# A change to a kernel

A Trainium2 kernel in raw Bass. Each change is traced through the code before it is run; then its result is given, and at the end why.

## The inputs

From the reference program:

~~~python
kernel_name = 'mk_seq_postln_d1_jaxref_r4_4c2e28'
~~~

The reference program's inputs, by name, type and shape:

~~~text
L0_attn_X: float32 [4, 2048, 256]
L0_attn_Wq: float32 [256, 256]
L0_attn_bq: float32 [256]
L0_attn_Wk: float32 [256, 256]
L0_attn_bk: float32 [256]
L0_attn_Wv: float32 [256, 256]
L0_attn_bv: float32 [256]
L0_ffn_router_w: float32 [256, 16]
L0_ffn_router_bias: float32 [16]
L0_ffn_expert_gate_w: float32 [15, 256, 128]
L0_ffn_expert_up_w: float32 [15, 256, 128]
L0_ffn_expert_down_w: float32 [15, 128, 256]
L0_ffn_conv_w: float32 [128, 256, 3]
L0_ffn_shared_up_w: float32 [256, 128]
L0_ffn_shared_down_w: float32 [128, 256]
~~~

## The kernel

This version passes the check below. Parts that the changes do not touch are left out, as marked.

~~~python
from contextlib import ExitStack
import concourse.bass as bass
from concourse import mybir
ALU = mybir.AluOpType
ACT = mybir.ActivationFunctionType
F32 = mybir.dt.float32
BF16 = mybir.dt.bfloat16
AX_X = mybir.AxisListType.X
ds = bass.ds
P = 128
BATCH, SEQ, D = 4, 2048, 256
HEADS, HD = 16, 16
BLK = 32
NBLK = SEQ // BLK
PAIRS = 1024 // BLK * 8
NH = BATCH * HEADS
HALVES = D // P
CHUNK = 512
CPB = SEQ // CHUNK
NCHUNK = BATCH * CPB
SCALE = 0.25
BIG = 1e9
VW = 32
KT = SEQ // P
UNITS = (KT + 1) * CPB
GRP = NBLK // 2
EXPERTS, INNER, TAPS = 15, 128, 3
EPS_LN, EPS_DEN = 1e-5, 1e-6
def prepare(nc, t, scr):
    with ExitStack() as ctx:
        def sb(name, shape, dt=F32):
            return ctx.enter_context(nc.sbuf_tensor(name, shape, dt))
        def sem(name):
            return ctx.enter_context(nc.semaphore(name))
        XSLOTS = 4
# ... lines 36 to 58 left out
        ps_qk = ctx.enter_context(nc.psum_tensor("ps_qk", [P, 4, CHUNK], F32))
        ps_v = ctx.enter_context(nc.psum_tensor("ps_v", [P, 2, CHUNK], F32))
        ps_m = ctx.enter_context(nc.psum_tensor("ps_m", [P, 2, CHUNK], F32))
        w_in = sem("w_in")
# ... lines 63 to 73 left out
        MU = 16
        LU = 8
        with nc.Block() as block:
            @block.sync
            def _(sp):
                for dst, src in ((wq, t["wq"]), (wk, t["wk"]), (wv, t["wv"]), (bias_qk, t["bias_qk"]),
                                 (bias_head, t["bias_head"]), (bv_row, t["bv"])):
                    sp.dma_start(dst[:], src).then_inc(w_in, 16)
                for k in range(NCHUNK):
                    if k >= XSLOTS:
                        sp.wait_ge(blocks_summed, k - XSLOTS + 1)
                    sp.dma_start(xt[:, k % XSLOTS], t["xt"][k]).then_inc(xt_in[k % XSLOTS], 16)
                sp.wait_ge(blocks_summed, NCHUNK)
                for k in range(XSLOTS):
                    sp.dma_start(xt[:, k], t["xt"][k]).then_inc(xt_in[k], 16)
                sp.wait_ge(m_free, 2 + MU + LU)
                sp.dma_start(scr["low"].rearrange("n q k -> q n k"),
                             lows[:].rearrange("q (n k) -> q n k", n=NH)).then_inc(low_stored, 16)
                sp.wait_ge(low_stored, 16)
                sp.dma_start(low[:], scr["low"].rearrange("n q k -> n (q k)")).then_inc(low_in, 16)
                def store_chunk(b, cc):
                    for u in range(4):
                        sp.wait_ge(p3_done, (b * CPB + cc) * 4 + u + 1 + 2)
                        dst = scr["q"] if u < 2 else scr["k"]
                        sp.dma_start(
                            dst[:, ds(b * D + (u % 2) * P, P), cc * CHUNK:(cc + 1) * CHUNK].rearrange("s p t -> p s t"),
                            parts[:, u]).then_inc(parts_stored[u], 16)
                    sp.wait_ge(v_packed, (b * CPB + cc + 1) * 2 + 2)
                    sp.dma_start(
                        scr["v"][ds(b * HEADS, HEADS), :, cc * 4:cc * 4 + 4].rearrange("h p t d -> p h (t d)"),
                        vs[:, cc % 2].rearrange("p h t d -> p h (t d)")).then_inc(v_stored[cc % 2], 16)
                with sp.Fori(0, BATCH - 1) as b:
                    for cc in range(CPB):
                        store_chunk(b, cc)
                        sp.wait_ge(v_ready, (b * CPB + cc + 1) * 2)
                        sp.dma_start(xt[:, cc], t["xt"][ds(b * CPB + cc + CPB, 1)].rearrange("o p a t -> (o p) a t"))\
                            .then_inc(xt_in[cc], 16)
                for cc in range(CPB):
                    store_chunk(BATCH - 1, cc)
                sp.wait_ge(m_free, 2 + MU + LU + BATCH)
                sp.dma_start(scr["vlow"].rearrange("n m d -> m n d"), vlow[:]).then_inc(out_stored, 16)
                sp.wait_ge(masks_ready, 1)
                sp.dma_start(scr["mask"].rearrange("n q k -> n (q k)"), maskb[:]).then_inc(out_stored, 16)
                sp.dma_start(scr["lowm"].rearrange("n q k -> n (q k)"), low[:]).then_inc(out_stored, 16)
                sp.dma_start(scr["rm"].rearrange("a n t -> n a t"), rm4[:]).then_inc(out_stored, 16)
                sp.wait_ge(out_stored, 16 * 4)
                for u in range(4):
                    sp.wait_ge(parts_stored[u], 16 * (NCHUNK + 1))
                for u in range(2):
                    sp.wait_ge(v_stored[u], 16 * (NCHUNK // 2 + 1))
            @block.gpsimd
            def _(pool):
                pool.sem_inc(p3_done, 2)
                nc.gpsimd.memset(ones_row[:], 1.0).then_inc(rows_set, 1)
                nc.gpsimd.memset(blk_row[:], float(BLK)).then_inc(rows_set, 1)
                nc.gpsimd.memset(vs[:], 0.0).then_inc(v_pad, 1)
                nc.gpsimd.memset(vlow[:], 0.0).then_inc(v_pad, 1)
                pool.wait_ge(v_pad, 2)
                nc.gpsimd.memset(vs[:, :, :, :, HD:HD + 1], 1.0).then_inc(v_pad, 1)
                nc.gpsimd.memset(vlow[:, :, HD:HD + 1], float(BLK)).then_inc(v_pad, 1)
                with pool.Fori(0, NCHUNK) as it:
                    for u in range(4):
                        n = it * 4 + u
                        xs = x32[:, u % 2]
                        pool.wait_ge(x_ready, n + 1 + 4)
                        nc.gpsimd.tensor_tensor(xs, xs, parts[:, u, 0], ALU.subtract).then_inc(r1_done, 1)
                        pool.wait_ge(p2_done, n + 1)
                        nc.gpsimd.tensor_tensor(parts[:, u, 2], xs, parts[:, u, 1], ALU.subtract).then_inc(p3_done, 1)
            @block.scalar
            def _(act):
                act.sem_inc(m_free, 2)
                act.sem_inc(x_ready, 4)
                act.sem_inc(v_packed, 2)
                for u in range(4):
                    act.sem_inc(parts_stored[u], 16)
                for u in range(2):
                    act.sem_inc(v_stored[u], 16)
                act.wait_ge(w_in, 16 * 6)
                nc.scalar.activation(bias_q[:], bias_qk[:, 0], ACT.Copy, scale=SCALE).then_inc(bias_ready, 1)
                act.wait_ge(bias_ready, 1)
                for u in range(MU):
                    act.wait_ge(m_ready, u + 1)
                    for i in range(2):
                        h = (u % 8) * 2 + i
                        last = nc.scalar.activation(qh[:, u // 8, h], ps_m[0:HD, u % 2, i * 256:(i + 1) * 256],
                                                    ACT.Identity, bias=bias_head[:, u // 8, h:h + 1], scale=1.0 / BLK)
                    last.then_inc(m_free, 1)
                for g in range(LU):
                    act.wait_ge(m_ready, MU + g + 1)
                    nc.scalar.activation(lows[:, g * 512:(g + 1) * 512], ps_m[0:NBLK, g % 2], ACT.Copy,
                                         scale=SCALE).then_inc(m_free, 1)
                act.wait_ge(v_pad, 4)
                for b in range(BATCH):
                    act.wait_ge(m_ready, MU + LU + b + 1)
                    nc.scalar.activation(vlow[:, b * HEADS:(b + 1) * HEADS, 0:HD],
                                         ps_m[0:NBLK, b % 2, 0:D].rearrange("p (h d) -> p h d", h=HEADS),
                                         ACT.Copy).then_inc(m_free, 1)
                def second_part(n, u):
                    act.wait_ge(r1_done, n + 1)
                    nc.scalar.activation(parts[:, u, 1], x32[:, u % 2], ACT.Copy).then_inc(p2_done, 1)
                with act.Fori(0, BATCH) as b:
                    for cc in range(CPB):
                        it = b * CPB + cc
                        for u in range(4):
                            n = it * 4 + u
                            act.wait_ge(qk_ready, n + 1)
                            act.wait_ge(parts_stored[u], (it + 1) * 16)
                            act.wait_ge(p3_done, n + 1)
                            bias, scale = (bias_q[:, u:u + 1], SCALE) if u < 2 else (bias_qk[:, 1, u - 2:u - 1], 1.0)
                            nc.scalar.activation(x32[:, u % 2], ps_qk[:, u], ACT.Identity, bias=bias, scale=scale)
                            nc.scalar.activation(parts[:, u, 0], ps_qk[:, u], ACT.Identity, bias=bias, scale=scale).then_inc(x_ready, 1)
                            if u:
                                second_part(n - 1, u - 1)
                        second_part(it * 4 + 3, 3)
                        act.wait_ge(v_stored[cc % 2], (b * 2 + cc // 2 + 1) * 16)
                        for j in range(2):
                            act.wait_ge(v_ready, it * 2 + j + 1)
                            nc.scalar.activation(
                                vs[:, cc % 2, :, 2 * j:2 * j + 2, 0:HD].rearrange("p h j d -> p j h d"),
                                ps_v[:, j].rearrange("p (j h d) -> p j h d", j=2, h=HEADS), ACT.Copy).then_inc(v_packed, 1)
            @block.vector
            def _(dve):
# ... lines 196 to 201 left out
                def step(ins):
                    steps[0] += 1
                    ins.then_inc(sel, 1)
                    dve.wait_ge(sel, steps[0])
# ... lines 206 to 235 left out
                with dve.Fori(0, 23) as j:
                    done = [0]
                    def turn(ins):
                        done[0] += 1
                        ins.then_inc(sel, 1)
                        dve.wait_ge(sel, base + j * per_bit + done[0])
                    turn(nc.vector.tensor_scalar(UJ, UJ, 0.5, None, ALU.mult))
                    turn(nc.vector.tensor_scalar(V, UJ, T, SG, ALU.add, ALU.mult))
# ... lines 244 to 266 left out
            def _(pe):
                pe.wait_ge(w_in, 16 * 6)
                pe.wait_ge(rows_set, 2)
                pe.wait_ge(blocks_summed, NCHUNK)
                for u in range(MU):
                    pe.wait_ge(m_free, u + 1)
                    w = (wq, wk)[u // 8]
                    for i in range(2):
                        h = (u % 8) * 2 + i
                        for a in range(HALVES):
                            last = nc.tensor.matmul(ps_m[0:HD, u % 2, i * 256:(i + 1) * 256], w[:, a, h * HD:(h + 1) * HD],
                                                    xsum[:, a], start=(a == 0), stop=(a == HALVES - 1))
                    last.then_inc(m_ready, 1)
                pe.wait_ge(m_free, 2 + MU)
                for g in range(LU):
                    pe.wait_ge(m_free, MU + g + 1)
                    for i in range(8):
                        b, h = divmod(g * 8 + i, HEADS)
                        last = nc.tensor.matmul(ps_m[0:NBLK, g % 2, i * NBLK:(i + 1) * NBLK],
                                                qh[:, 0, h, b * NBLK:(b + 1) * NBLK], qh[:, 1, h, b * NBLK:(b + 1) * NBLK],
                                                start=True, stop=True)
                    last.then_inc(m_ready, 1)
                for b in range(BATCH):
                    pe.wait_ge(m_free, MU + LU + b + 1)
                    out = ps_m[0:NBLK, b % 2, 0:D]
                    for a in range(HALVES):
                        nc.tensor.matmul(out, xsum[:, a, b * NBLK:(b + 1) * NBLK], wv[:, a], start=(a == 0), stop=False)
                    nc.tensor.matmul(out, blk_row[:], bv_row[:], start=False, stop=True).then_inc(m_ready, 1)
                with pe.Fori(0, BATCH) as b:
                    for cc in range(CPB):
                        it = b * CPB + cc
                        pe.wait_ge(xt_in[cc], (b + 1 + NCHUNK // XSLOTS) * 16)
                        for u in range(4):
                            pe.wait_ge(x_ready, it * 4 + u + 1)
                            w = (wq, wk)[u // 2]
                            for a in range(HALVES):
                                last = nc.tensor.matmul(ps_qk[:, u], w[:, a, (u % 2) * P:(u % 2 + 1) * P], xt[:, cc, a],
                                                        start=(a == 0), stop=(a == HALVES - 1))
                            last.then_inc(qk_ready, 1)
                        for j in range(2):
                            pe.wait_ge(v_packed, it * 2 + j + 1)
                            for i in range(2):
                                out = ps_v[:, j, i * D:(i + 1) * D]
                                tok = slice((2 * j + i) * P, (2 * j + i + 1) * P)
                                for a in range(HALVES):
                                    nc.tensor.matmul(out, xt[:, cc, a, tok], wv[:, a], start=(a == 0), stop=False)
                                last = nc.tensor.matmul(out, ones_row[:], bv_row[:], start=False, stop=True)
                            last.then_inc(v_ready, 1)
def attend(nc, t, scr, att):
    with ExitStack() as ctx:
        def sb(name, shape, dt=F32):
            return ctx.enter_context(nc.sbuf_tensor(name, shape, dt))
        def sem(name):
            return ctx.enter_context(nc.semaphore(name))
        SLOTS = 3
        PTS = 8
        BODY = 6
        TURNS = (NH - 4) // BODY
        HALFK = SEQ // 2
        MASK = slice(2 * GRP, 3 * GRP)
        qa, qb, ka = (sb(n, [P, SLOTS, SEQ], BF16) for n in ("qa", "qb", "ka"))
# ... lines 328 to 330 left out
        mta, mtb = (sb(n, [3 * GRP, NH, NBLK], BF16) for n in ("mta", "mtb"))
# ... lines 332 to 337 left out
        mx = sb("mx", [P, SLOTS, KT, 3])
# ... lines 339 to 346 left out
        s1 = ctx.enter_context(nc.psum_tensor("s1", [P, 2, HALFK], F32))
        s2 = ctx.enter_context(nc.psum_tensor("s2", [P, 2, CHUNK], F32))
        acc = ctx.enter_context(nc.psum_tensor("acc", [P, 2, CHUNK], F32))
        start_in, consts, const2 = sem("start_in"), sem("consts"), sem("const2")
        mt_ready, mt_done = sem("mt_ready"), sem("mt_done")
        head_in = [sem(f"head_in{k}") for k in range(SLOTS)]
        expanded = sem("expanded")
        shifted = sem("shifted")
        s1_ready, s1_free = sem("s1_ready"), sem("s1_free")
        low_copied, full_max, rounded, mb_ready = sem("low_copied"), sem("full_max"), sem("rounded"), sem("mb_ready")
# ... lines 357 to 359 left out
        ROWS = 18
        HEAD_IN = 16 * (ROWS + 4)
        PV_FREE = PTS
        BPOS = (21, 37, 57)
        OWN = 5
        RING = UNITS + CPB
        TILES = 2 * KT
        FIRST = CPB - 1
        def pos(r, nxt):
            return r + (r > OWN) + (sum(x < r for x in BPOS) if nxt else 0)
        def bank2(p):
            return (FIRST + p) % 2
        def place(n, r):
            return (n * UNITS + r) % PTS
        per_unit = [0] * (UNITS + 1)
        per_unit[0] = per_unit[UNITS - 1] = 2
        for q in range(UNITS // 4 - 1):
            if q in (6, 10):
                per_unit[4 * q + 3] += 2
            else:
                early = 2 * (4 * q + 1 in (OWN, *BPOS))
                per_unit[4 * q + 2] += early
                per_unit[4 * q + 3] += 3 - early
                per_unit[4 * q + 4] += 1
        assert sum(per_unit) == 2 * TILES
        def pass1_products(r):
            return list(range(sum(per_unit[:r]), sum(per_unit[:r + 1])))
        def pass1_units(r):
            return [w // 2 for w in pass1_products(r) if w % 2]
        with nc.Block() as block:
            @block.sync
            def _(sp):
                for a in range(4):
                    src = scr["rm"][a].rearrange("n t -> (n t)").unsqueeze(0).to_broadcast([GRP, NH * KT])
                    sp.dma_start(rmx[a * GRP:(a + 1) * GRP], src).then_inc(start_in, 16)
                sp.dma_start(mask_in[:], scr["mask"].rearrange("n q k -> q n k")).then_inc(start_in, 16)
                def load(m, slot):
                    def rows(dst, at, src, part):
                        sp.dma_start(dst[at:at + HD, slot], src[part, ds(m * HD, HD)]).then_inc(head_in[slot], 16)
                    for at, pq, pk in ((0, 0, 0), (16, 0, 1), (32, 1, 0), (48, 1, 1), (96, 0, 2), (112, 2, 0)):
                        rows(qa, at, scr["q"], pq)
                        rows(qb, at, scr["q"], pq)
                        rows(ka, at, scr["k"], pk)
                    one = ds(m, 1)
                    sp.dma_start(v[:, slot, 0:KT], scr["v"][one].rearrange("o p t d -> (o p) t d")).then_inc(head_in[slot], 16)
                    for i in range(2):
                        sp.dma_start(v[i * NBLK:(i + 1) * NBLK, slot, KT + i],
                                     scr["vlow"][one].rearrange("o m d -> (o m) d")).then_inc(head_in[slot], 16)
                    sp.dma_start(lw[0:NBLK, slot], scr["lowm"][one].rearrange("o q k -> (o q) k")).then_inc(head_in[slot], 16)
                def load_after(n, slot):
                    sp.wait_ge(pv_done, n * UNITS + PV_FREE)
                    load(n + 2, slot)
                load(0, 0)
                load(1, 1)
                load(2, 2)
                with sp.Fori(0, TURNS) as i:
                    for h in range(1, BODY + 1):
                        load_after(i * BODY + h, (h + 2) % SLOTS)
                load_after(NH - 3, (NH - 1) % SLOTS)
            @block.gpsimd
            def _(pool):
                nc.gpsimd.memset(ident[:], 0.0).then_inc(consts, 1)
                nc.gpsimd.memset(identf[:], 0.0).then_inc(consts, 1)
                nc.gpsimd.memset(spread[:], 0.0).then_inc(consts, 1)
                nc.gpsimd.memset(onehot[:], 0.0).then_inc(consts, 1)
                pool.wait_ge(consts, 4 + 1)
                def diagonal(ap, pattern):
                    return nc.gpsimd.affine_select(out=ap, in_=ap, compare_op=ALU.not_equal, fill=1.0, base=0,
                                                   pattern=pattern, channel_multiplier=1)
                diagonal(ident[:], [[-1, P]]).then_inc(const2, 1)
                diagonal(identf[:], [[-1, GRP]]).then_inc(const2, 1)
                diagonal(spread[0:NBLK].rearrange("p (b t) -> p b t", t=BLK), [[-1, NBLK], [0, BLK]]).then_inc(const2, 1)
                diagonal(onehot[:].rearrange("p (g b t) -> p g b t", g=2, t=BLK), [[0, 2], [-1, GRP], [0, BLK]]).then_inc(const2, 1)
                def expand(m, slot, half):
                    q, mt = ((qa, mta), (qb, mtb))[half]
                    one = mt[MASK, ds(m, 1)].rearrange("p o b -> p (o b)")
                    nc.gpsimd.tensor_copy(q[MASK, slot].rearrange("p (b t) -> p b t", t=BLK),
                                          one.unsqueeze(2).to_broadcast([GRP, NBLK, BLK])).then_inc(expanded, 1)
                def low_max(m, slot):
                    nc.gpsimd.tensor_copy(mx[:, slot, :, 2], rmx[:, ds(m * KT, KT)]).then_inc(low_copied, 1)
                    pool.wait_ge(low_copied, m + 1)
                def rounding(m, slot, c):
                    k, cols = m * CPB + c + 1, slice(c * 4, c * 4 + 4)
                    pool.wait_ge(full_max, k)
                    nc.gpsimd.tensor_tensor(mb[:, slot, cols], mfull[:, slot, cols], nothing[:], ALU.add).then_inc(rounded, 1)
                    pool.wait_ge(rounded, k)
                    nc.gpsimd.tensor_tensor(md[:, slot, cols], mfull[:, slot, cols], mb[:, slot, cols], ALU.subtract).then_inc(mb_ready, 1)
                def shift(m, slot, c, ring):
                    pool.wait_ge(s2_free, ring + 1 + 2)
                    for q in (qa, qb):
                        part = q[MASK, slot, c * CHUNK:(c + 1) * CHUNK]
                        last = nc.gpsimd.tensor_tensor(part, part, spread[MASK, c * CHUNK:(c + 1) * CHUNK], ALU.subtract)
                    last.then_inc(shifted, 1)
                pool.wait_ge(mt_done, 16)
                pool.wait_ge(const2, 8)
                pool.wait_ge(start_in, 16 * 5)
                for m in range(2):
                    low_max(m, m)
                    for half in range(2):
                        expand(m, m, half)
                    pool.wait_ge(expanded, 2 * m + 2)
                for c in range(CPB - 1):
                    rounding(0, 0, c)
                    shift(0, 0, c, c)
                    pool.wait_ge(shifted, c + 1)
                rounding(0, 0, CPB - 1)
                def step(n, j, more):
                    shift(n, j, CPB - 1, FIRST + n * RING + OWN + 1)
                    pool.wait_ge(shifted, (n + 1) * CPB)
                    for c in range(CPB - 1):
                        rounding(n + 1, (j + 1) % SLOTS, c)
                        shift(n + 1, (j + 1) % SLOTS, c, FIRST + n * RING + BPOS[c] + 2 + c)
                        pool.wait_ge(shifted, (n + 1) * CPB + c + 1)
                        if more and c < 2:
                            pool.wait_ge(pv_done, n * UNITS + PV_FREE)
                            if c == 0:
                                low_max(n + 2, (j + 2) % SLOTS)
                            expand(n + 2, (j + 2) % SLOTS, c)
                            pool.wait_ge(expanded, 2 * (n + 2) + c + 1)
                    rounding(n + 1, (j + 1) % SLOTS, CPB - 1)
                step(0, 0, True)
# ... lines 481 to 487 left out
            def _(act):
                act.sem_inc(s2_free, 2)
                def shift(m, slot, c, ring, bank):
                    act.wait_ge(mb_ready, m * CPB + c + 1)
                    cols = slice(c * 4, c * 4 + 4)
                    nc.scalar.activation(me[:, slot, cols], md[:, slot, cols], ACT.Exp)
                    act.wait_ge(s2_ready, ring + 1)
                    nc.scalar.activation(spread[MASK, c * CHUNK:(c + 1) * CHUNK], s2[MASK, bank],
                                         ACT.Copy).then_inc(s2_free, 1)
                def evacuate(n, c):
                    act.wait_ge(pv_done, PV_FREE + n * UNITS + (c + 1) * (KT + 1))
                    nc.scalar.activation(os_[:, c % 2], acc[:, c % 2], ACT.Copy).then_inc(os_ready, 1)
                def step(n, j, par, nxt, before):
                    for r in range(UNITS):
                        c, k = divmod(r, KT + 1)
                        p = pos(r, nxt)
                        act.wait_ge(s2_ready, FIRST + n * RING + p + 1)
                        act.wait_ge(pv_done, n * UNITS + r + 1)
                        n_cols = CHUNK // 2 if k == KT else CHUNK
                        nc.scalar.activation(pt[:, place(par, r), 0:n_cols], s2[:, bank2(p), 0:n_cols], ACT.Exp).then_inc(s2_free, 1)
                        if r == OWN:
                            shift(n, j, CPB - 1, FIRST + n * RING + p + 1, bank2(p + 1))
                        if nxt and r in BPOS:
                            shift(n + 1, (j + 1) % SLOTS, BPOS.index(r), FIRST + n * RING + p + 1, bank2(p + 1))
                        if k == 5 and c:
                            evacuate(n, c - 1)
                        elif k == 5 and before:
                            evacuate(n - 1, CPB - 1)
                act.wait_ge(const2, 8)
                for c in range(CPB - 1):
                    shift(0, 0, c, c, c % 2)
                step(0, 0, 0, True, False)
                with act.Fori(0, TURNS) as i:
                    for h in range(1, BODY + 1):
                        step(i * BODY + h, h % SLOTS, h, True, True)
                for n in range(NH - 3, NH):
                    step(n, n % SLOTS, n, n < NH - 1, True)
                evacuate(NH - 1, CPB - 1)
            @block.vector
            def _(dve):
                dve.sem_inc(s1_free, 2)
                dve.sem_inc(acc_free, 2)
                nc.vector.memset(lw[MASK], 0.0).then_inc(consts, 1)
                nc.vector.memset(v[NBLK:P, :, KT], 0.0).then_inc(const2, 1)
                nc.vector.memset(v[0:NBLK, :, KT + 1], 0.0).then_inc(const2, 1)
                nc.vector.memset(nothing[:], 0.0).then_inc(const2, 1)
                dve.wait_ge(consts, 5)
                nc.vector.memset(lw[2 * GRP:2 * GRP + 1], -1.0).then_inc(const2, 1)
                for g in range(8):
                    dve.wait_ge(mt_ready, g + 1)
                    bank = s1[:].rearrange("p g (h c) -> p (g h) c", c=CHUNK)[:, g % 4]
                    for q, mt in enumerate((mta, mtb)):
                        nc.vector.tensor_copy(mt[MASK, g * 8:(g + 1) * 8].rearrange("p n b -> p (n b)"),
                                              bank[q * GRP:(q + 1) * GRP]).then_inc(mt_done, 1)
                dve.wait_ge(const2, 8)
                for k in range(SLOTS):
                    nc.vector.tensor_copy(ka[MASK, k], onehot[:])
                for a in range(4):
                    last = nc.vector.tensor_copy(fold[a * GRP:(a + 1) * GRP], identf[:])
                last.then_inc(consts, 1)
                def row_max(m, slot, u):
                    dve.wait_ge(s1_ready, m * TILES + u + 1)
                    nc.vector.reduce_max(mx[:, slot, u // 2, u % 2:u % 2 + 1], s1[:, u % 2], AX_X).then_inc(s1_free, 1)
                    if u % 8 == 7:
                        cols = slice(u // 8 * 4, u // 8 * 4 + 4)
                        dve.wait_ge(s1_free, m * TILES + u + 1 + 2)
                        nc.vector.reduce_max(mfull[:, slot, cols], mx[:, slot, cols], AX_X).then_inc(full_max, 1)
                def normalise(n, slot, c, part):
                    k, cols = n * CPB + c + 1, slice(c * 4, c * 4 + 4)
                    o = acc[:, c % 2, 0:4 * VW].rearrange("p (j d) -> p j d", d=VW)
                    if part == 0:
                        dve.wait_ge(o_ready, k)
                        nc.vector.scalar_tensor_tensor(den[:, 0], me[:, slot, cols], EPS_DEN,
                                                       o[:, :, HD:HD + 1].rearrange("p j d -> p (j d)"), ALU.mult, ALU.add).then_inc(den_done, 1)
                    elif part == 1:
                        dve.wait_ge(den_done, k)
                        nc.vector.reciprocal(den[:, 1], den[:, 0]).then_inc(rec_done, 1)
                    else:
                        dve.wait_ge(rec_done, k)
                        dst = att[:, ds(n, 1), cols].rearrange("p o j d -> p (o j) d")
                        nc.vector.tensor_tensor(dst, o[:, :, 0:HD], den[:, 1].unsqueeze(2).to_broadcast([P, 4, HD]), ALU.mult).then_inc(acc_free, 1)
                def step(n, j, nxt, before):
                    for r in range(UNITS):
                        c, k = divmod(r, KT + 1)
                        if nxt:
                            for u in pass1_units(r):
                                row_max(n + 1, (j + 1) % SLOTS, u)
                        if k in (12, 14, 16) and c:
                            normalise(n, j, c - 1, (k - 12) // 2)
                        elif k in (12, 14, 16) and before:
                            normalise(n - 1, (j - 1) % SLOTS, CPB - 1, (k - 12) // 2)
                for u in range(TILES):
                    row_max(0, 0, u)
                step(0, 0, True, False)
                with dve.Fori(0, TURNS) as i:
                    for h in range(1, BODY + 1):
                        step(i * BODY + h, h % SLOTS, True, True)
                for n in range(NH - 3, NH):
                    step(n, n % SLOTS, n < NH - 1, True)
                for part in range(3):
                    normalise(NH - 1, (NH - 1) % SLOTS, CPB - 1, part)
            @block.tensor
            def _(pe):
# ... lines 591 to 593 left out
                for g in range(8):
                    if g >= 4:
                        pe.wait_ge(mt_done, 2 * (g - 3))
                    bank = s1[:].rearrange("p g (h c) -> p (g h) c", c=CHUNK)[:, g % 4]
                    for i in range(8):
                        last = nc.tensor.matmul(bank[0:NBLK, i * NBLK:(i + 1) * NBLK], mask_in[:, g * 8 + i],
                                                ident[0:NBLK, 0:NBLK], start=True, stop=True)
                    last.then_inc(mt_ready, 1)
                pe.wait_ge(mt_done, 16)
                pe.wait_ge(consts, 6)
                def product1(m, slot, w):
                    u, i = divmod(w, 2)
# ... lines 606 to 628 left out
                def shift(m, slot, c, ring, bank):
                    pe.wait_ge(mb_ready, m * CPB + c + 1)
                    pe.wait_ge(s2_free, ring + 1)
                    for i in range(4):
                        tq = c * 4 + i
                        last = nc.tensor.matmul(s2[MASK, bank, i * P:(i + 1) * P], mb[:, slot, tq:tq + 1].to_broadcast([P, GRP]),
                                                ident[:], start=True, stop=True)
                    last.then_inc(s2_ready, 1)
# ... lines 637 to 650 left out
                def fold_sums(n, c, i):
                    if i == 0:
                        pe.wait_ge(os_ready, n * CPB + c + 1)
                    mm = nc.tensor.matmul(acc[:, c % 2, i * VW:(i + 1) * VW], os_[:, c % 2, i * P:(i + 1) * P], fold[:],
                                          start=True, stop=True)
                    if i == 3:
                        mm.then_inc(o_ready, 1)
                def four_times_v(n, slot, par, q, nxt):
                    for r in range(4 * q, 4 * q + 4):
                        times_v(n, slot, par, r, pos(r, nxt))
                def step(n, j, par, nxt, before, turn=None):
                    if nxt:
                        pe.wait_ge(expanded, 2 * (n + 2))
                        pe.wait_ge(head_in[(j + 1) % SLOTS], turn * HEAD_IN)
                    for r in range(UNITS):
                        c, k = divmod(r, KT + 1)
                        p = pos(r, nxt)
                        tile2(n, j, r, p)
                        if nxt:
                            for w in pass1_products(r):
                                product1(n + 1, (j + 1) % SLOTS, w)
                        if r % 4 == 1:
                            if r > 1:
                                four_times_v(n, j, par, r // 4 - 1, nxt)
                            elif before:
                                four_times_v(n - 1, (j - 1) % SLOTS, par + 1, UNITS // 4 - 1, True)
                        if r == OWN:
                            shift(n, j, CPB - 1, FIRST + n * RING + p + 1, bank2(p + 1))
                        if nxt and r in BPOS:
                            shift(n + 1, (j + 1) % SLOTS, BPOS.index(r), FIRST + n * RING + p + 1, bank2(p + 1))
                        if 8 <= k < 12 and c:
                            fold_sums(n, c - 1, k - 8)
                        elif 8 <= k < 12 and before:
                            fold_sums(n - 1, CPB - 1, k - 8)
                pe.wait_ge(expanded, 2)
                pe.wait_ge(head_in[0], HEAD_IN)
                for w in range(2 * TILES):
# ... lines 688 to 690 left out
                step(0, 0, 0, True, False, 1)
                with pe.Fori(0, TURNS) as i:
                    for h in range(1, BODY + 1):
                        step(i * BODY + h, h % SLOTS, h, True, True, i * (BODY // SLOTS) + (h + 1) // SLOTS + 1)
                for n in range(NH - 3, NH):
                    step(n, n % SLOTS, n, n < NH - 1, True, (n + 1) // SLOTS + 1)
                four_times_v(NH - 1, (NH - 1) % SLOTS, NH - 1, UNITS // 4 - 1, False)
                for i in range(4):
                    fold_sums(NH - 1, CPB - 1, i)
def ffn(nc, t, att, out):
    with ExitStack() as ctx:
        def sb(name, shape, dt=F32):
            return ctx.enter_context(nc.sbuf_tensor(name, shape, dt))
        def sem(name):
            return ctx.enter_context(nc.semaphore(name))
        TJ = CHUNK // P
        ITEMS = EXPERTS + 1
        RING = ITEMS + 2
        TURN_AFTER, ROUTE_AFTER = 8, 10
        gate_w = sb("gate_w", [P, EXPERTS, HALVES, INNER])
        up_w = sb("up_w", [P, EXPERTS, HALVES, INNER])
        down_w = sb("down_w", [INNER, EXPERTS, D])
        conv_w = sb("conv_w", [P, TAPS, HALVES, INNER])
        sup_w = sb("sup_w", [P, HALVES, INNER])
        sdown_w = sb("sdown_w", [INNER, D])
        router_w = sb("router_w", [P, HALVES, HEADS])
        router_b = sb("router_b", [1, HEADS])
        ones = sb("ones", [1, P])
        eps = sb("eps", [P, 1])
        zero = sb("zero", [P, HALVES, TAPS - 1])
# ... lines 721 to 731 left out
        top = sb("top", [P, TJ, 8])
        col = sb("col", [P, 4, TJ])
        carrier = sb("carrier", [P, 1])
        sg = sb("sg", [P, 2, CHUNK])
        hh = sb("hh", [P, 2, CHUNK])
        ysum = sb("ysum", [P, TJ, D])
        y = sb("y", [P, 2, TJ, D])
        gu = ctx.enter_context(nc.psum_tensor("gu", [P, 2, 2, CHUNK], F32))
        yd = ctx.enter_context(nc.psum_tensor("yd", [P, 2, TJ, D], F32))
        w_in, consts = sem("ffn_w_in"), sem("ffn_consts")
        x_in = [sem(f"x_in{k}") for k in range(2)]
        y_out = [sem(f"y_out{k}") for k in range(2)]
        seq = sem("seq")
        gu_ready = sem("gu_ready")
        silu_done, h_ready, yd_ready, yd_free = (sem(n) for n in ("silu_done", "h_ready", "yd_ready", "yd_free"))
        var1, std1, var2, std2 = (sem(n) for n in ("var1", "std1", "var2", "std2"))
        x1_ready, xt_ready, logit_ready, exp_done = (sem(n) for n in ("x1_ready", "xt_ready", "logit_ready", "exp_done"))
        y_ready = sem("y_ready")
        def place(e):
            return e + (e > TURN_AFTER) + (e > ROUTE_AFTER)
        TURN, ROUTE = place(TURN_AFTER) + 1, place(ROUTE_AFTER) + 1
        FIRST = 2
        FRONT, TAIL = 16, 3
        PER = FRONT + TAIL
        with nc.Block() as block:
            @block.sync
            def _(sp):
                for dst, name in ((router_w, "router"), (router_b, "router_bias"), (gate_w, "gate"), (up_w, "up"),
                                  (down_w, "down"), (conv_w, "conv"), (sup_w, "shared_up"), (sdown_w, "shared_down")):
                    sp.dma_start(dst[:], t[name]).then_inc(w_in, 16)
                def tokens(ap, ch):
                    return ap[ds(ch * CHUNK, CHUNK)].rearrange("(j p) d -> p j d", p=P)
                def load(ch, s):
                    sp.dma_start(xin[:, s], tokens(t["x"], ch)).then_inc(x_in[s], 16)
                def store(ch, s):
                    sp.wait_ge(y_ready, ch + 1)
                    sp.dma_start(tokens(out, ch), y[:, s]).then_inc(y_out[s], 16)
                load(0, 0)
                load(1, 1)
                with sp.Fori(0, BATCH - 1) as b:
                    for cc in range(CPB):
                        store(b * CPB + cc, cc % 2)
                        load(b * CPB + cc + 2, cc % 2)
                for cc in range(CPB):
                    store(NCHUNK - CPB + cc, cc % 2)
                    if cc < 2:
                        load(NCHUNK - CPB + cc + 2, cc % 2)
                for s in range(2):
                    sp.wait_ge(y_out[s], 16 * (NCHUNK // 2 + 1))
            @block.gpsimd
            def _(pool):
                nc.gpsimd.memset(identity[:], 0.0).then_inc(consts, 1)
                nc.gpsimd.memset(ones[:], 1.0).then_inc(consts, 1)
                nc.gpsimd.memset(eps[:], EPS_LN).then_inc(consts, 1)
                nc.gpsimd.memset(zero[:], 0.0).then_inc(consts, 1)
                pool.wait_ge(consts, 4)
                nc.gpsimd.affine_select(out=identity[:], in_=identity[:], compare_op=ALU.not_equal, fill=1.0, base=0,
                                        pattern=[[-1, P]], channel_multiplier=1).then_inc(consts, 1)
            @block.scalar
            def _(act):
                for k in range(2):
                    act.sem_inc(y_out[k], 16)
                act.wait_ge(consts, 5)
                def root(var, ready, done, count, s):
                    act.wait_ge(ready, count)
                    nc.scalar.activation(std[:, s], var, ACT.Sqrt, bias=eps[:, 0:1]).then_inc(done, 1)
                def front_ln(ch, s):
                    root(mv[:, 0, :, 1], var1, std1, ch + 1, 0)
                def front_turn(ch, s, first, ring, slot):
                    act.wait_ge(gu_ready, ring + 1)
                    before = zero[:] if first else xT[:, 1 - s, :, CHUNK:CHUNK + TAPS - 1]
                    nc.scalar.activation(xT[:, s, :, 0:TAPS - 1], before, ACT.Copy)
                    nc.scalar.activation(xT[:, s, :, TAPS - 1:], gu[:, slot], ACT.Copy).then_inc(xt_ready, 1)
                def front_exp(ch):
                    act.wait_ge(logit_ready, ch + 1)
                    nc.scalar.activation(prob[:], prob[:], ACT.Exp).then_inc(exp_done, 1)
                def chunk(ch, s, nxt, first_next):
                    for e in range(ITEMS):
                        p = place(e) if nxt else e
                        act.wait_ge(gu_ready, FIRST + ch * RING + p + 1)
                        act.wait_ge(h_ready, ch * ITEMS + e + 1)
                        nc.scalar.activation(sg[:, e % 2], gu[:, p % 2, 0], ACT.Silu).then_inc(silu_done, 1)
                        if nxt and e == 4:
                            front_ln(ch + 1, 1 - s)
                        if nxt and e == TURN_AFTER:
                            front_turn(ch + 1, 1 - s, first_next, FIRST + ch * RING + TURN, TURN % 2)
                        if nxt and e == ROUTE_AFTER:
                            front_exp(ch + 1)
                    root(mv[:, 1, :, 1], var2, std2, ch + 1, 1)
                front_ln(0, 0)
                front_turn(0, 0, True, 0, 0)
                front_exp(0)
                with act.Fori(0, BATCH - 1) as b:
                    for cc in range(CPB):
                        chunk(b * CPB + cc, cc % 2, True, cc == CPB - 1)
                for cc in range(CPB):
                    chunk(NCHUNK - CPB + cc, cc % 2, cc < CPB - 1, False)
            @block.vector
            def _(dve):
                dve.sem_inc(h_ready, 2)
                dve.sem_inc(yd_free, 2)
                dve.wait_ge(w_in, 16 * 8)
                def normalise(dst, src, which, seq_at):
                    nc.vector.reciprocal(rstd[:, which], std[:, which]).then_inc(seq, 1)
                    dve.wait_ge(seq, seq_at)
                    for j in range(TJ):
                        last = nc.vector.tensor_scalar(dst[:, j], src[:, j], mv[:, which, j, 0:1], rstd[:, which, j:j + 1],
                                                       ALU.subtract, ALU.mult)
                    return last
                def variance(src, which, seq_at):
                    for j in range(TJ):
# ... lines 843 to 866 left out
                def front_d(ch, s, base):
                    done = [4]
                    def step(ins):
                        done[0] += 1
                        ins.then_inc(seq, 1)
                        dve.wait_ge(seq, base + done[0])
                    def wide(c):
                        return c.unsqueeze(2).to_broadcast([P, TJ, HEADS])
# ... lines 875 to 945 left out
                front_d(0, 0, 0)
                with dve.Fori(0, BATCH - 1) as b:
                    for cc in range(CPB):
                        chunk(b * CPB + cc, b, cc, cc % 2, True)
                for cc in range(CPB):
                    chunk(NCHUNK - CPB + cc, BATCH - 1, cc, cc % 2, cc < CPB - 1)
            @block.tensor
            def _(pe):
                pe.sem_inc(yd_ready, 2)
                pe.wait_ge(w_in, 16 * 8)
                pe.wait_ge(consts, 5)
                def front_turn(ch, s, slot):
                    pe.wait_ge(x1_ready, ch + 1)
                    for a in range(HALVES):
                        for j in range(TJ):
                            last = nc.tensor.transpose(gu[:, slot, a, j * P:(j + 1) * P], x1[:, s, j, a * P:(a + 1) * P], identity[:])
                    last.then_inc(gu_ready, 1)
                def front_route(ch, s, slot):
                    pe.wait_ge(xt_ready, ch + 1)
                    for j in range(TJ):
                        o = gu[:, slot, 0, j * HEADS:(j + 1) * HEADS]
                        for a in range(HALVES):
                            c0 = TAPS - 1 + j * P
                            nc.tensor.matmul(o, xT[:, s, a, c0:c0 + P], router_w[:, a], start=(a == 0), stop=False)
                        last = nc.tensor.matmul(o, ones[:], router_b[:], start=False, stop=True)
                    last.then_inc(gu_ready, 1)
                def item_read(ch, e):
                    pe.wait_ge(h_ready, ch * ITEMS + e + 1 + 2)
                def up(ch, s, e, p, nxt):
                    if nxt and p - 2 == TURN:
                        pe.wait_ge(xt_ready, ch + 2)
# ... lines 977 to 996 left out
                    last.then_inc(gu_ready, 1)
                def down(ch, e):
                    pe.wait_ge(h_ready, ch * ITEMS + e + 1 + 2)
                    pe.wait_ge(yd_free, ch * ITEMS + e + 1)
                    w = down_w[:, e] if e < EXPERTS else sdown_w[:]
                    for j in range(TJ):
                        last = nc.tensor.matmul(yd[:, e % 2, j], hh[:, e % 2, j * P:(j + 1) * P], w, start=True, stop=True)
                    last.then_inc(yd_ready, 1)
# ... lines 1005 to 1009 left out
                            down(ch, e - 1)
                        if nxt and e == TURN_AFTER:
                            item_read(ch, TURN_AFTER - 1)
                            front_turn(ch + 1, 1 - s, TURN % 2)
                        if nxt and e == ROUTE_AFTER:
                            item_read(ch, ROUTE_AFTER - 1)
                            front_route(ch + 1, 1 - s, ROUTE % 2)
                    down(ch, ITEMS - 1)
                front_turn(0, 0, 0)
                front_route(0, 0, 1)
                with pe.Fori(0, BATCH - 1) as b:
                    for cc in range(CPB):
                        chunk(b * CPB + cc, cc % 2, True)
                for cc in range(CPB):
                    chunk(NCHUNK - CPB + cc, cc % 2, cc < CPB - 1)
def scratch(nc):
    def dram(name, shape, dt=F32):
        return nc.dram_tensor(name, shape, dt).ap()
    return {
# ... lines 1029 to 1037 left out
_IN = {
# ... lines 1039 to 1041 left out
    "router": [P, HALVES, HEADS], "router_bias": [1, HEADS],
    "gate": [P, EXPERTS, HALVES, INNER], "up": [P, EXPERTS, HALVES, INNER], "down": [INNER, EXPERTS, D],
    "conv": [P, TAPS, HALVES, INNER], "shared_up": [P, HALVES, INNER], "shared_down": [INNER, D],
}
def build(nc, t, out):
    scr = scratch(nc)
    prepare(nc, t, scr)
    with ExitStack() as ctx:
        att = ctx.enter_context(nc.sbuf_tensor("att", [P, NH, KT, HD], F32))
        attend(nc, t, scr, att)
        ffn(nc, t, att, out)
def kernel(L0_attn_X, L0_attn_Wq, L0_attn_bq, L0_attn_Wk, L0_attn_bk, L0_attn_Wv, L0_attn_bv, L0_ffn_router_w,
           L0_ffn_router_bias, L0_ffn_expert_gate_w, L0_ffn_expert_up_w, L0_ffn_expert_down_w, L0_ffn_conv_w,
           L0_ffn_shared_up_w, L0_ffn_shared_down_w):
    import numpy as np
    import concourse.bacc as bacc
    from concourse.bass_utils import run_bass_kernel_spmd
    def rows(w):
        return np.asarray(w).reshape(HALVES, P, -1).transpose(1, 0, 2)
    def experts(w):
        return np.asarray(w).reshape(EXPERTS, HALVES, P, INNER).transpose(2, 0, 1, 3)
    x, bq, bk = (np.asarray(a) for a in (L0_attn_X, L0_attn_bq, L0_attn_bk))
    arrays = {
        "xt": x.reshape(NCHUNK, CHUNK, HALVES, P).transpose(0, 3, 2, 1),
        "x": x.reshape(BATCH * SEQ, D),
        "wq": rows(np.asarray(L0_attn_Wq).T), "wk": rows(np.asarray(L0_attn_Wk).T), "wv": rows(np.asarray(L0_attn_Wv).T),
        "bias_qk": np.stack([bq.reshape(HALVES, P).T, bk.reshape(HALVES, P).T], axis=1),
        "bias_head": np.stack([bq.reshape(HEADS, HD).T, bk.reshape(HEADS, HD).T], axis=1),
        "bv": np.asarray(L0_attn_bv).reshape(1, D),
        "router": rows(L0_ffn_router_w), "router_bias": np.asarray(L0_ffn_router_bias).reshape(1, HEADS),
        "gate": experts(L0_ffn_expert_gate_w), "up": experts(L0_ffn_expert_up_w),
        "down": np.asarray(L0_ffn_expert_down_w).transpose(1, 0, 2),
        "conv": np.asarray(L0_ffn_conv_w).transpose(2, 1, 0).reshape(TAPS, HALVES, P, INNER).transpose(2, 0, 1, 3),
        "shared_up": rows(L0_ffn_shared_up_w), "shared_down": np.asarray(L0_ffn_shared_down_w),
    }
    arrays = {"in_" + n: np.ascontiguousarray(a) for n, a in arrays.items()}
    nc = bacc.Bacc("TRN2", target_bir_lowering=False, num_devices=1)
    t = {n: nc.dram_tensor("in_" + n, shape, F32, kind="ExternalInput").ap() for n, shape in _IN.items()}
    out = nc.dram_tensor("out", [BATCH * SEQ, D], F32, kind="ExternalOutput").ap()
    build(nc, t, out)
    r = run_bass_kernel_spmd(nc, [arrays], core_ids=[0])
    return r.results[0]["out"].reshape(BATCH, SEQ, D)
~~~

## The check

Each version is built for the chip and then run in the instruction-level simulator with its race detector on. The run must end, and the outputs must be finite and agree with the reference within bounds. A version can fail by a data race, a semaphore race, a deadlock, NaN or inf, wrong values, a read of memory that it has not written, or a refusal by the build. The simulator fills memory that was never written with NaN and refuses most reads of bytes that still belong to an earlier tile. The race detector takes semaphore waits and drains, with what follows from them, as order. Queue order serves between TensorE's matmuls and transposes, except in the row-tile case below; on another engine it does not order a compute instruction's write after an earlier compute instruction's read, whatever the distance. It also counts as data races, when nothing orders them, two engines on one PSUM bank and 32-partition quadrant, reads included; two matmuls from different row tiles of one tiling mode into one bank and quadrant; and two Pool instructions in which different Q7 cores both read or both write the same 16 partitions, the cores being counted from each operand's start partition. A wait on an engine's compute instruction covers its earlier compute instructions. Most reads of SBUF or PSUM bytes last written under another tensor's name are refused, padding included.

## Change 1, to the kernel above

~~~diff
--- before.py
+++ after.py
@@ -312,7 +312,7 @@
                                     nc.tensor.matmul(out, xt[:, cc, a, tok], wv[:, a], start=(a == 0), stop=False)
                                 last = nc.tensor.matmul(out, ones_row[:], bv_row[:], start=False, stop=True)
                             last.then_inc(v_ready, 1)
-def attend(nc, t, scr, att):
+def attend(nc, t, scr, att, early):
     with ExitStack() as ctx:
         def sb(name, shape, dt=F32):
             return ctx.enter_context(nc.sbuf_tensor(name, shape, dt))
@@ -377,9 +377,9 @@
             if q in (6, 10):
                 per_unit[4 * q + 3] += 2
             else:
-                early = 2 * (4 * q + 1 in (OWN, *BPOS))
-                per_unit[4 * q + 2] += early
-                per_unit[4 * q + 3] += 3 - early
+                ahead = 2 * (4 * q + 1 in (OWN, *BPOS))
+                per_unit[4 * q + 2] += ahead
+                per_unit[4 * q + 3] += 3 - ahead
                 per_unit[4 * q + 4] += 1
         assert sum(per_unit) == 2 * TILES
         def pass1_products(r):
@@ -412,6 +412,8 @@
                 load(0, 0)
                 load(1, 1)
                 load(2, 2)
+                for dst, name, done in early:
+                    sp.dma_start(dst[:], t[name]).then_inc(done, 16)
                 with sp.Fori(0, TURNS) as i:
                     for h in range(1, BODY + 1):
                         load_after(i * BODY + h, (h + 2) % SLOTS)
@@ -453,11 +455,11 @@
                 pool.wait_ge(mt_done, 16)
                 pool.wait_ge(const2, 8)
                 pool.wait_ge(start_in, 16 * 5)
-                for m in range(2):
-                    low_max(m, m)
-                    for half in range(2):
-                        expand(m, m, half)
-                    pool.wait_ge(expanded, 2 * m + 2)
+                low_max(0, 0)
+                low_max(1, 1)
+                for half in range(2):
+                    expand(1, 1, half)
+                pool.wait_ge(expanded, 4)
                 for c in range(CPB - 1):
                     rounding(0, 0, c)
                     shift(0, 0, c, c)
@@ -539,6 +541,11 @@
                     for q, mt in enumerate((mta, mtb)):
                         nc.vector.tensor_copy(mt[MASK, g * 8:(g + 1) * 8].rearrange("p n b -> p (n b)"),
                                               bank[q * GRP:(q + 1) * GRP]).then_inc(mt_done, 1)
+                    if g == 0:
+                        dve.wait_ge(mt_done, 2)
+                        for q, mt in ((qa, mta), (qb, mtb)):
+                            nc.vector.tensor_copy(q[MASK, 0].rearrange("p (b t) -> p b t", t=BLK),
+                                                  mt[MASK, 0].unsqueeze(2).to_broadcast([GRP, NBLK, BLK])).then_inc(expanded, 1)
                 dve.wait_ge(const2, 8)
                 for k in range(SLOTS):
                     nc.vector.tensor_copy(ka[MASK, k], onehot[:])
@@ -697,7 +704,7 @@
                 four_times_v(NH - 1, (NH - 1) % SLOTS, NH - 1, UNITS // 4 - 1, False)
                 for i in range(4):
                     fold_sums(NH - 1, CPB - 1, i)
-def ffn(nc, t, att, out):
+def ffn(nc, t, att, out, gate_w, up_w, w_in):
     with ExitStack() as ctx:
         def sb(name, shape, dt=F32):
             return ctx.enter_context(nc.sbuf_tensor(name, shape, dt))
@@ -707,8 +714,6 @@
         ITEMS = EXPERTS + 1
         RING = ITEMS + 2
         TURN_AFTER, ROUTE_AFTER = 8, 10
-        gate_w = sb("gate_w", [P, EXPERTS, HALVES, INNER])
-        up_w = sb("up_w", [P, EXPERTS, HALVES, INNER])
         down_w = sb("down_w", [INNER, EXPERTS, D])
         conv_w = sb("conv_w", [P, TAPS, HALVES, INNER])
         sup_w = sb("sup_w", [P, HALVES, INNER])
@@ -738,7 +743,7 @@
         y = sb("y", [P, 2, TJ, D])
         gu = ctx.enter_context(nc.psum_tensor("gu", [P, 2, 2, CHUNK], F32))
         yd = ctx.enter_context(nc.psum_tensor("yd", [P, 2, TJ, D], F32))
-        w_in, consts = sem("ffn_w_in"), sem("ffn_consts")
+        consts = sem("ffn_consts")
         x_in = [sem(f"x_in{k}") for k in range(2)]
         y_out = [sem(f"y_out{k}") for k in range(2)]
         seq = sem("seq")
@@ -756,9 +761,6 @@
         with nc.Block() as block:
             @block.sync
             def _(sp):
-                for dst, name in ((router_w, "router"), (router_b, "router_bias"), (gate_w, "gate"), (up_w, "up"),
-                                  (down_w, "down"), (conv_w, "conv"), (sup_w, "shared_up"), (sdown_w, "shared_down")):
-                    sp.dma_start(dst[:], t[name]).then_inc(w_in, 16)
                 def tokens(ap, ch):
                     return ap[ds(ch * CHUNK, CHUNK)].rearrange("(j p) d -> p j d", p=P)
                 def load(ch, s):
@@ -767,6 +769,9 @@
                     sp.wait_ge(y_ready, ch + 1)
                     sp.dma_start(tokens(out, ch), y[:, s]).then_inc(y_out[s], 16)
                 load(0, 0)
+                for dst, name in ((router_w, "router"), (router_b, "router_bias"),
+                                  (down_w, "down"), (conv_w, "conv"), (sup_w, "shared_up"), (sdown_w, "shared_down")):
+                    sp.dma_start(dst[:], t[name]).then_inc(w_in, 16)
                 load(1, 1)
                 with sp.Fori(0, BATCH - 1) as b:
                     for cc in range(CPB):
@@ -830,7 +835,6 @@
             def _(dve):
                 dve.sem_inc(h_ready, 2)
                 dve.sem_inc(yd_free, 2)
-                dve.wait_ge(w_in, 16 * 8)
                 def normalise(dst, src, which, seq_at):
                     nc.vector.reciprocal(rstd[:, which], std[:, which]).then_inc(seq, 1)
                     dve.wait_ge(seq, seq_at)
@@ -952,7 +956,6 @@
             @block.tensor
             def _(pe):
                 pe.sem_inc(yd_ready, 2)
-                pe.wait_ge(w_in, 16 * 8)
                 pe.wait_ge(consts, 5)
                 def front_turn(ch, s, slot):
                     pe.wait_ge(x1_ready, ch + 1)
@@ -1016,6 +1019,7 @@
                             front_route(ch + 1, 1 - s, ROUTE % 2)
                     down(ch, ITEMS - 1)
                 front_turn(0, 0, 0)
+                pe.wait_ge(w_in, 16 * 8)
                 front_route(0, 0, 1)
                 with pe.Fori(0, BATCH - 1) as b:
                     for cc in range(CPB):
@@ -1048,8 +1052,10 @@
     prepare(nc, t, scr)
     with ExitStack() as ctx:
         att = ctx.enter_context(nc.sbuf_tensor("att", [P, NH, KT, HD], F32))
-        attend(nc, t, scr, att)
-        ffn(nc, t, att, out)
+        gate_w, up_w = (ctx.enter_context(nc.sbuf_tensor(n, [P, EXPERTS, HALVES, INNER], F32)) for n in ("gate_w", "up_w"))
+        w_in = ctx.enter_context(nc.semaphore("ffn_w_in"))
+        attend(nc, t, scr, att, ((gate_w, "gate", w_in), (up_w, "up", w_in)))
+        ffn(nc, t, att, out, gate_w, up_w, w_in)
 def kernel(L0_attn_X, L0_attn_Wq, L0_attn_bq, L0_attn_Wk, L0_attn_bk, L0_attn_Wv, L0_attn_bv, L0_ffn_router_w,
            L0_ffn_router_bias, L0_ffn_expert_gate_w, L0_ffn_expert_up_w, L0_ffn_expert_down_w, L0_ffn_conv_w,
            L0_ffn_shared_up_w, L0_ffn_shared_down_w):
~~~

### Trace

**Step 1. The hunks, in order.**
1. `attend` gains a parameter `early`.
2. The local `early` in the `per_unit` loop becomes `ahead`.
3. sync in `attend`: after `load(2, 2)`, one DMA per entry of `early`, into `gate_w` and `up_w`, +16 each on `ffn_w_in`.
4. gpsimd: `expand(0, 0, half)` is removed, as is the wait `expanded >= 2`. `low_max(0, 0)`, `low_max(1, 1)`, two `expand(1, 1, ...)` and a wait for 4 remain.
5. vector: at `g == 0`, a wait `mt_done >= 2`, then two copies `mta`/`mtb` -> `qa`/`qb[MASK, 0]`, +1 each on `expanded`.
6. `ffn` takes `gate_w, up_w, w_in` and drops its own allocations and semaphore.
7. sync in `ffn`: six weight DMAs move after `load(0, 0)`.
8. DVE loses `wait_ge(w_in, 128)`. On PE that wait moves to between `front_turn` and `front_route`.
9. `build` allocates the two weights and the semaphore outside `attend`.

**Step 2. Does the rename alter the schedule?** `ahead` takes the same values (0 or 2). For an ordinary `q` the additions are 3 + 1 = 4, and for q in (6, 10) they are 2. The total is 4 + 13·4 - 4·2 + 2·4 + 4 = 64. The parts: `UNITS` = 17·4 = 68, so q runs over 0..15, 16 values, of which 14 are ordinary: 14·4 = 56, 2·2 = 4, plus 2 + 2 = 4 for the ends, sum 64. The first expression was built wrongly; 64 = 2·`TILES` stands by the second count. The parameter `early` is not shadowed when sync reads it.

**Step 3. Early weight DMAs.** Each tensor takes 15·2·128·4 = 15360 bytes per partition, 30720 together, live through `attend` beside `att` at 65536. Several `attend` allocations are left out, so the total cannot be formed. `w_in` receives 2·16 in `attend` and 6·16 in `ffn`, which is 128. The PE wait for 128 needs every increment, so no subset can meet it. PE's weight reads in `front_route` and in the chunks follow that wait, and `front_turn` reads only `x1` and `identity`, covered by `x1_ready` and `consts >= 5`.

**Step 4. Does DVE need the removed `w_in` wait?** The printed DVE lines read `std`, `mv` and sources, no weight. `variance`, `front_a` to `front_d` and `chunk` are partly left out, so nothing is claimed about those lines.

**Step 5. New DVE copies, operands.** `GRP` = 32, `MASK` = 64:96, `NBLK` = 64, `BLK` = 32. `mt[MASK, 0]` is [32, 64], broadcast to [32, 64, 32]. The output `q[MASK, 0]` is [32, 2048] seen as [32, 64, 32]. Both are bf16 in SBUF from partition 64, so they are legal. At `g == 0` heads 0..7 of `mta` and `mtb` have just been written, and `dve.wait_ge(mt_done, 2)` closes that read-after-write, which the Trainium skill's VectorE page says needs a semaphore on one engine. The loads of slot 0 write partitions 0..63 and 96..127, disjoint from 64..95.

**Step 6. Can different increments meet `expanded >= 2`?** DVE gives 1 and 2. Pool's `expand(1, ...)` gives 3 and 4, issued after `pool.wait_ge(mt_done, 16)`. The sixteenth `mt_done` comes from the DVE copy at g = 7, later than the two DVE expansions, and a wait on an engine's compute instruction covers its earlier compute instructions. So Pool's increments follow DVE's. PE's `expanded >= 2` means exactly DVE's two, and `step(0)` waits for 4, all of them. Later waits 2·(n+2) keep their counts. Pool's first `shift(0, 0, 0, ...)` modifies `qa[MASK, 0]` after the same waits, so it is ordered after DVE's writes.

**Step 7. What else did the old `expanded >= 2` carry?** Formerly Pool ran `low_max(0, 0)`, waited `low_copied >= 1`, then expanded head 0. PE's wait for 2 therefore also covered `tensor_copy(mx[:, slot, :, 2], rmx...)`. Who reads `mx[:, 0, :, 2]`? DVE at u = 7: `reduce_max(mfull[:, slot, cols], mx[:, slot, cols], AX_X)` with slot 0, cols 0:4, all three inner entries. Its printed waits are `s1_ready >= 8` and `s1_free >= 10`. The second is fed by DVE itself plus the initial 2. No wait on `low_copied` stands in `row_max`, which is printed whole.

**Step 8. Is there another path from Pool's copy to that reduce?** `s1_ready` comes from PE. Before head 0's products PE waits `mt_done >= 16` (DVE), `consts >= 6` (four early Pool memsets, two DVE), `expanded >= 2` (now DVE only) and `head_in[0]` (sync, whose first loads wait for nothing of Pool's). DVE waits `const2 >= 8`: four Pool diagonals and four DVE memsets, all issued before `low_max(0, 0)`. None of these follows the Pool copy. `product1` and three lines of the head-0 loop are left out; the printed lines give no edge there.

**Step 9. Middle and last heads.** For head 1, PE's wait for 4 includes `expand(1, ...)`, after `low_copied >= 2`. For head n+2, `low_max` precedes `expand` and is waited for. For head 63 the same holds. At u = 15, 23 and 31 of head 0 the reduces read cols 4:8, 8:12 and 12:16 with the same missing edge. The gap is confined to head 0.

**Step 10. What would it look like?** In time, Pool's copy starts near `mt_done` 16, while DVE's first `mfull` reduce waits for sixteen products and eight reductions. The value is likely present, so NaN or wrong numbers are unlikely. The detector goes by waits, not by timing, and it finds a Pool write and a DVE read of the same `mx` bytes with nothing between them.

**Step 11. Deadlock?** DVE's new wait is on its own two copies, already issued. PE needs `mt_done >= 2` only at g = 4. No cycle appears.

**Step 12. Weighing.** The foremost fault is the lost order between Pool's `low_max(0, 0)` and DVE's first `mfull` reduce, missing on every schedule by the printed lines. The space total and unprinted lines are the remaining doubts. A data race on `mx` is forecast.

Verdict before the run: it fails with a data race (chance of passing: 8 in 100).

### Result

The version failed with a data race.

~~~text
RaceCondition: Single-core race (core 0)
READ(mx) without proper synchronization with prior op WRITE(mx) which is Pool instruction #164, but this READ is only synchronized with Pool instructions through #163.
Prior Instruction I-1770 :  PL TensorCopy wait:S[start_in]>=80 out=[dt.float32@mx_set+2:[[144, 128], [3, 16]]] in=[dt.float32@rmx_set:[[1024, 128], [1, 16]]]  update:S[low_copied]++1
Current Instruction I-6612 : DVE TensorReduce wait:S[s1_free]>=10 out=[dt.float32@mfull_set:[[48, 128], [1, 4]]] in=[dt.float32@mx_set:[[144, 128], [3, 4], [1, 3]]] op=AluOpType.max axis=AxisListType.X  update:S[full_max]++1
~~~

## Trying a fix

Steps 7 and 8 found it: Pool #164, I-1770, is `low_max(0, 0)` writing `mx`; DVE's I-6612 reduces cols 0:4 behind only `s1_free` >= 10. DVE must wait for `low_copied` 1 before head 0's maxima; waiting there spares PE's early start.

~~~diff
--- before.py
+++ after.py
@@ -584,4 +584,5 @@
                         elif k in (12, 14, 16) and before:
                             normalise(n - 1, (j - 1) % SLOTS, CPB - 1, (k - 12) // 2)
+                dve.wait_ge(low_copied, 1)
                 for u in range(TILES):
                     row_max(0, 0, u)
~~~

The wait orders all four `mfull` reduces of head 0 after Pool's first copy. Pool's second `low_copied` increment follows its own wait for 1, so the count is sound. That copy needs `mt_done` 16, `const2` 8 and `start_in` 80, none of which depends on the waiting DVE loop, so no cycle is seen. Later heads keep their order through `expanded`. The remaining risk is a second fault in left-out `ffn` lines that lost the DVE wait on `w_in`. Chance of passing: 87 in 100.

The patched version passed the check.

The run confirms that the wait cures the fault and that the space, the `ffn` hunks and the counts hold in the check; no hunk was tested alone, and the patched version was not run on a chip. "behind only `s1_free` >= 10" is false: `s1_ready` >= 8 stands before it too. The first eight row maxima read no copied value, so their overlap with Pool's copy is given up; a wait at `u == 7` would keep it.

## Why change 1 failed

The check's race rule, confirmed by the message, takes only semaphore waits and drains as order between engines. Before the change Pool waited `low_copied >= 1` ahead of head 0's expansions, so PE's `expanded >= 2`, and through `s1_ready` DVE, followed the copy. The change gave head 0's two expansions to DVE, so that wait no longer covers Pool's `low_max(0, 0)`. The Trainium skill's architecture page says engines synchronise only through semaphores, so a chip could read those bytes of `mx` before the low maxima are in them; Pool's copy probably has ample lead in time.

The trace in hindsight. The forecast was right, by the real cause. Steps 7 and 8 decided it.

Step 2 is false where "The total is 4 + 13·4 - 4·2 + 2·4 + 4" is given as 64: that sum is 60. The step then corrects it: 56 + 4 + 4 = 64.

Step 9's claim that u = 15, 23 and 31 have "the same missing edge" is a guess. The head-0 product loop is partly left out, and a PE `shift` there would carry `mb_ready`, hence the copy, to later reduces. Step 8 also rests partly on those lines; the result settles it for u = 7. The patched version's pass settles the doubts on space, on the removed DVE `w_in` wait and on deadlock, for the simulator.

To carry over. When work counted by a semaphore moves to another engine, list every earlier instruction of the old engine that the semaphore's wait also covered, such as `low_max` before `expand`. Check that whatever reads or overwrites the bytes they touch is still ordered after them by another path, and add a wait where it is not.
